# A change to a kernel

A Trainium2 kernel in Tile for eight cores. Each change is traced through the code before it is run; then its result is given, and at the end why.

## The inputs

From the reference program:

~~~python
kernel_name = 'mk_decoder_preln_d1_seqx_r8_2ab441'
~~~

The reference program's inputs, by name, type and shape, before any split over the cores:

~~~text
x: bfloat16 [4, 256, 128]
ctx_1024: bfloat16 [4, 256, 128]
L0_attn_W_qkv: bfloat16 [3072, 128]
L0_attn_b_qkv: bfloat16 [3072]
L0_attn_W_o: bfloat16 [128, 1024]
L0_attn_b_o: bfloat16 [128]
L0_xattn_Wq: bfloat16 [128, 128]
L0_xattn_bq: bfloat16 [128]
L0_xattn_Wk: bfloat16 [128, 128]
L0_xattn_bk: bfloat16 [128]
L0_xattn_Wv: bfloat16 [128, 128]
L0_xattn_bv: bfloat16 [128]
L0_xattn_Wo: bfloat16 [128, 128]
L0_xattn_bo: bfloat16 [128]
L0_ffn_Wr: bfloat16 [128, 8]
L0_ffn_br: bfloat16 [8]
L0_ffn_W1: bfloat16 [8, 128, 512]
L0_ffn_b1: bfloat16 [8, 512]
L0_ffn_W2: bfloat16 [8, 512, 128]
L0_ffn_b2: bfloat16 [8, 128]
~~~

## The kernel

This version passes the check below.

~~~python
import concourse.tile as tile, concourse.bass as bass
from concourse import mybir
from concourse.replica_groups import get_cc_xor_peer_info
BF = mybir.dt.bfloat16
F32 = mybir.dt.float32
A = mybir.ActivationFunctionType
AX = mybir.AxisListType
ALU = mybir.AluOpType
EPS_RMS = 1.1920929e-07
EPS_LN = 1e-05
ET = mybir.EngineType
I32 = mybir.dt.int32
DEN_LO, DEN_HI = 1.0e-25, 1.0e25
def input_shard_spec():
    return {
        "x": (("core_a", "core_b"), None, None),
        "ctx_1024": (("core_a", "core_b"), None, None),
        "L0_attn_W_qkv": ("hbm", None),
        "L0_attn_b_qkv": ("hbm",),
        "L0_attn_W_o": (None, "hbm"),
    }
def kernel(tc, ins, outs):
    nc = tc.nc
    out = outs[0]
    G = [list(range(8))]
    PE, DVE, ACT, POOL, SP = nc.tensor, nc.vector, nc.scalar, nc.gpsimd, nc.sync
    with tc.sbuf_pool(name="sb", bufs=1) as sb, tc.psum_pool(name="pp", bufs=7) as pp, tc.psum_pool(name="pw", bufs=1) as pw, \
            tc.manual_schedule(engines={ET.PE, ET.DVE, ET.Activation, ET.Pool, ET.SP}):
        def S(name, shape, dt=BF):
            return sb.tile(shape, dt, name=name)
        def bank():
            return pp.tile([128, 512], F32, name="bank")
        def bankb():
            return pp.tile([128, 1024], BF, name="bankb", tag="bank")
        def row(ap):
            return ap.rearrange("(o n) -> o n", o=1)
        def col(ap):
            return ap.rearrange("(p o) -> p o", o=1)
        xt = S("xt", [128, 2, 128])
        wqkv = S("wqkv", [128, 4, 3, 128])
        bq4 = S("bq4", [128, 128, 3])
        ctx = S("ctx", [128, 2, 128])
        wo = S("wo", [128, 4, 128])
        xw = {n: S("x" + n, [128, 128]) for n in ("Wk", "Wv", "Wq", "Wo")}
        xbc = {n: S("x" + n, [128, 1]) for n in ("bq", "bk", "bv")}
        xbo = S("xbo", [1, 128])
        xo = S("xo", [128, 128])
        bo = S("bo", [128, 128])
        wr = S("wr", [128, 8])
        br = S("br", [1, 8])
        b1c = S("b1c", [128, 128])
        b2 = S("b2", [128, 128])
        w1 = S("w1", [128, 8, 512])
        w2 = S("w2", [128, 8, 4, 128])
        zb = S("zb", [128, 512])
        DVE.memset(zb[:], 0.0)
        DVE.memset(bq4[:], 0.0)
        POOL.memset(b2[:], 0.0)
        POOL.memset(b1c[:, 32:128], 0.0)
        SP.dma_start(out=xt[:], in_=ins["x"][0].rearrange("(b p) d -> p b d", p=128))
        SP.dma_start(out=wqkv[:], in_=ins["L0_attn_W_qkv"].rearrange("(g p c) d -> p g c d", p=128, c=3))
        ACT.dma_start(out=bq4[0:4], in_=ins["L0_attn_b_qkv"].rearrange("(g p c) -> g p c", p=128, c=3))
        ACT.preload_act_table_set("natural_log_exp_and_others")
        ACT.dma_start(out=xbc["bk"][:], in_=col(ins["L0_xattn_bk"]))
        SP.dma_start(out=ctx[:], in_=ins["ctx_1024"][0].rearrange("(b p) d -> p b d", p=128))
        SP.dma_start(out=xw["Wk"][:], in_=ins["L0_xattn_Wk"][:, :])
        SP.dma_start(out=wo[:], in_=ins["L0_attn_W_o"].rearrange("o (g p) -> o g p", p=128))
        SP.dma_start(out=xw["Wv"][:], in_=ins["L0_xattn_Wv"][:, :])
        SP.dma_start(out=b1c[:, 0:32].rearrange("p (e c) -> p e c", c=4), in_=ins["L0_ffn_b1"].rearrange("e (p c) -> p e c", c=4))
        pid = SP.partition_id()
        SP.dma_start(out=xo[:], in_=ins["x"][0].rearrange("(p t) d -> p t d", t=2)[:, bass.ds(pid % 2, 1), :].rearrange("p t d -> p (t d)"))
        SP.dma_start(out=bo[:], in_=ins["L0_attn_b_o"][:].partition_broadcast(128))
        SP.dma_start(out=xbc["bv"][:], in_=col(ins["L0_xattn_bv"]))
        SP.dma_start(out=xbo[:], in_=row(ins["L0_xattn_bo"]))
        SP.dma_start(out=xw["Wo"][:], in_=ins["L0_xattn_Wo"][:, :])
        SP.dma_start(out=xw["Wq"][:], in_=ins["L0_xattn_Wq"][:, :])
        SP.dma_start(out=xbc["bq"][:], in_=col(ins["L0_xattn_bq"]))
        SP.dma_start(out=b2[0:8, :], in_=ins["L0_ffn_b2"][:, :])
        SP.dma_start(out=wr[:], in_=ins["L0_ffn_Wr"][:, :])
        SP.dma_start(out=br[:], in_=row(ins["L0_ffn_br"]))
        scratch = pw.tile([128, 512], F32, name="scratch")
        def warm(n, cols=512):
            for _ in range(n):
                PE.matmul(scratch[:, 0:cols], lhsT=zb[:, 0:128], rhs=zb[:, 0:cols], start=True, stop=True)
        mk0 = S("mk0", [128, 2, 256])
        DVE.memset(mk0[:], 0.0)
        epsr = S("epsr", [128, 2], F32)
        POOL.memset(epsr[:, 0:1], EPS_RMS * EPS_LN)
        POOL.memset(epsr[:, 1:2], EPS_LN)
        idf = S("idf", [128, 128], F32)
        POOL.memset(idf[:], 0.0)
        POOL.affine_select(out=idf[:], in_=idf[:], compare_op=ALU.not_equal, fill=1.0, base=0, pattern=[[-1, 128]], channel_multiplier=1)
        idb = S("idb", [128, 128])
        POOL.affine_select(out=mk0[:, :, 0:128], in_=mk0[:, :, 0:128], compare_op=ALU.is_ge, fill=-1.0e30, base=0, pattern=[[0, 2], [1, 128]], channel_multiplier=-1)
        onec = S("onec", [128, 1], F32)
        DVE.memset(onec[:], 1.0)
        ones = S("ones", [1, 128])
        DVE.memset(ones[:], 1.0)
        onesf = S("onesf", [1, 128], F32)
        DVE.memset(onesf[:], 1.0)
        V9 = S("V9", [128, 2, 16, 9])
        DVE.memset(V9[:, :, :, 8:9], 1.0)
        DVE.tensor_copy(idb[:], idf[:])
        pidv = DVE.partition_id()
        hm = S("hm", [128, 16], F32)
        POOL.memset(hm[:], 1.0)
        POOL.affine_select(out=hm[:], in_=hm[:], compare_op=ALU.is_ge, fill=0.0, base=0, pattern=[[-8, 16]], channel_multiplier=1)
        POOL.affine_select(out=hm[:], in_=hm[:], compare_op=ALU.is_ge, fill=0.0, base=7, pattern=[[8, 16]], channel_multiplier=-1)
        hm4 = S("hm4", [128, 4], F32)
        bkf = S("bkf", [128, 1], F32)
        bqxf = S("bqxf", [128, 1], F32)
        POOL.tensor_copy(bkf[:], xbc["bk"][:])
        POOL.dma_start(out=w1[:], in_=ins["L0_ffn_W1"].rearrange("e d h -> d e h"))
        POOL.dma_start(out=w2[:], in_=ins["L0_ffn_W2"].rearrange("e (p c) d -> p e c d", c=4))
        xb = S("xb", [128, 128], F32)
        POOL.tensor_add(xb[:], xo[:], bo[:])
        Wof = S("Wof", [128, 128], F32)
        wrf = S("wrf", [128, 8], F32)
        brf = S("brf", [1, 8], F32)
        POOL.tensor_copy(Wof[:], xw["Wo"][:])
        POOL.tensor_copy(bqxf[:], xbc["bq"][:])
        POOL.tensor_copy(wrf[:], wr[:])
        POOL.tensor_copy(brf[:], br[:])
        b1f = S("b1f", [128, 32], F32)
        POOL.tensor_copy(b1f[:], b1c[:, 0:32])
        def check_rows(d, name):
            n = d.shape[-1]
            c1 = S(name + "c", [128, n], F32)
            c2 = S(name + "d", [128, n], F32)
            cnt = S(name + "n", [128, 1], F32)
            DVE.tensor_scalar(c1[:], d, DEN_LO, None, op0=ALU.is_ge)
            DVE.scalar_tensor_tensor(c2[:], d, DEN_HI, c1[:], op0=ALU.is_le, op1=ALU.mult, accum_out=cnt[:])
            return cnt
        def check_sum(cnt):
            p = bank()
            PE.matmul(p[0:1, 0:1], lhsT=cnt[:], rhs=onec[:], start=True, stop=True)
            return p
        def check_flag(p, n, name):
            fl = S(name, [1, 1], I32)
            DVE.tensor_scalar(fl[:], p[0:1, 0:1], 128.0 * n - 0.5, None, op0=ALU.is_lt)
            return fl
        def load_flag(fl):
            return nc.values_load(fl[0:1, 0:1], engines=(ET.Pool, ET.Activation, ET.PE, ET.DVE), min_val=0, max_val=1,
                                  skip_runtime_bounds_check_because="the flag is the result of a comparison")
        def rstd(mv, name, rms):
            r = S(name, list(mv.shape[:-1]) + [1], F32)
            ACT.activation(r[:], mv[..., 1:2], A.Ln, bias=epsr[:, 0:1] if rms else epsr[:, 1:2], scale=(1.0 + EPS_RMS) if rms else 1.0)
            ACT.activation(r[:], r[:], A.Exp, scale=-0.5)
            return r
        warm(2)
        st = S("st", [128, 2, 6], F32)
        mv = S("mv", [128, 2, 2], F32)
        for b in range(2):
            DVE.bn_stats(st[:, b, :], xt[:, b, :])
        for b in range(2):
            DVE.bn_aggr(mv[:, b, :], st[:, b, :])
        rs = rstd(mv, "rs", True)
        nt = S("nt", [128, 2, 128])
        for b in range(2):
            DVE.tensor_scalar(nt[:, b, :], xt[:, b, :], mv[:, b, 0:1], rs[:, b, :], op0=ALU.subtract, op1=ALU.mult)
        UH = [(0, 2), (1, 3), (4, 6), (5, 7), (0, 2, 4, 6), (1, 3, 5, 7)]
        UN = [256, 256, 256, 256, 128, 128]
        St = [None] * 6
        def smask(u):
            St[u] = bank()
            rhs = mk0[:].rearrange("p a b -> p (a b)") if u < 4 else mk0[:, 0:1, 0:128].to_broadcast([128, 4, 128])
            PE.matmul(St[u][:], lhsT=idb[:], rhs=rhs, start=True, stop=False)
        WT = [S(f"WT{c}", [128, 4, 128]) for c in range(3)]
        def wtrans(c):
            p = bankb()
            for g in range(4):
                PE.transpose(p[:, g * 128 : (g + 1) * 128], wqkv[:, g, c, :], idb[:])
            return p
        def flat(t):
            return t[:].rearrange("p a b -> p (a b)")
        qkp = {}
        qkT = {(c, i): S(f"qkT{c}{i}", [128, 2, 256]) for c in range(2) for i in range(2)}
        def qkfill(c, i):
            qkp[c, i] = bank()
            PE.matmul(qkp[c, i][:], lhsT=bq4[:, :, c], rhs=idb[:, 2 * i : 2 * i + 2].unsqueeze(2).to_broadcast([128, 2, 256]), start=True, stop=False)
        def proj(c, i):
            for a in range(2):
                PE.matmul(qkp[c, i][:, a * 256 : (a + 1) * 256], lhsT=WT[c][:, 2 * i + a, :], rhs=nT[:], start=False, stop=(a == 1))
        def qkevac(eng, c, i):
            if eng is ACT:
                ACT.copy(flat(qkT[c, i]), qkp[c, i][:])
            else:
                DVE.tensor_copy(flat(qkT[c, i]), qkp[c, i][:])
        def smm(*us):
            for i in range(len(UH[us[0]])):
                for u in us:
                    h, n = UH[u][i], UN[u]
                    g, r = h // 2, slice(64 * (h % 2), 64 * (h % 2) + 64)
                    kb = 0 if u < 4 else 1
                    PE.matmul(St[u][:, i * n : (i + 1) * n], lhsT=qkT[1, g // 2][r, g % 2, kb * 128 : (kb + 1) * 128], rhs=qkT[0, g // 2][r, g % 2, kb * 128 : 256],
                              start=False, stop=(i == len(UH[u]) - 1))
        Eu = [S(f"E{u}", [128, len(UH[u]), UN[u]]) for u in range(6)]
        dens = S("dens", [128, 16], F32)
        UO = [0, 2, 4, 6, 8, 12]
        den = [dens[:, UO[u] : UO[u] + len(UH[u])] for u in range(6)]
        vs = [S(f"vs{u}", [128, len(UH[u]), 64]) for u in range(6)]
        junk = S("junk", [128, 256])
        def sexp(u, acc):
            n = UN[u]
            if acc:
                for i in range(len(UH[u])):
                    ACT.activation(Eu[u][:, i, :], St[u][:, i * n : (i + 1) * n], A.Exp, accum_out=dens[:, UO[u] + i : UO[u] + i + 1])
            else:
                ACT.activation(flat(Eu[u]), St[u][:], A.Exp)
        def ssum(u):
            for i in range(len(UH[u])):
                DVE.tensor_scalar(junk[:, 0 : UN[u]], Eu[u][:, i, :], 1.0, None, op0=ALU.mult, op1=ALU.add, accum_out=dens[:, UO[u] + i : UO[u] + i + 1])
        pv = [None, None]
        rec = [S(f"rec{u}", [128, len(UH[u])], F32) for u in range(6)]
        def vrec(u):
            DVE.reciprocal(rec[u][:], den[u])
        def vscale(u):
            n = len(UH[u])
            h0 = UH[u][0]
            src = pv[0 if u < 4 else 1][:].rearrange("p (h d) -> p h d", d=64)[:, h0 : h0 + 2 * n - 1 : 2, :]
            DVE.tensor_tensor(vs[u][:], src, rec[u][:].unsqueeze(2).to_broadcast([128, n, 64]), op=ALU.mult)
        smask(0)
        smask(1)
        warm(2)
        pw1 = wtrans(1)
        DVE.tensor_copy(flat(WT[1]), pw1[:, 0:512])
        pw0 = wtrans(0)
        ACT.copy(flat(WT[0]), pw0[:, 0:512])
        pT = bankb()
        for b in range(2):
            PE.transpose(pT[:, b * 128 : (b + 1) * 128], nt[:, b, :], idb[:])
        qkfill(1, 0)
        qkfill(0, 0)
        nT = S("nT", [128, 256])
        DVE.tensor_copy(nT[:], pT[:, 0:256])
        pc = bankb()
        for b in range(2):
            PE.transpose(pc[:, b * 128 : (b + 1) * 128], ctx[:, b, :], idb[:])
        cT = S("cT", [128, 256])
        DVE.tensor_copy(cT[:], pc[:, 0:256])
        proj(1, 0)
        proj(0, 0)
        qkevac(ACT, 0, 0)
        qkevac(DVE, 1, 0)
        qkfill(0, 1)
        proj(0, 1)
        qkfill(1, 1)
        proj(1, 1)
        smm(0, 1)
        sexp(0, True)
        sexp(1, True)
        pk = bank()
        PE.matmul(pk[:, 0:256], lhsT=xw["Wk"][:], rhs=cT[:], start=True, stop=True)
        qkevac(DVE, 0, 1)
        qkevac(DVE, 1, 1)
        pw2 = wtrans(2)
        DVE.tensor_copy(flat(WT[2]), pw2[:, 0:512])
        smask(2)
        smask(3)
        def pvmm(kb):
            pv[kb] = bank()
            for g in range(4):
                PE.matmul(pv[kb][:, g * 128 : (g + 1) * 128], lhsT=idb[:, g : g + 1].to_broadcast([128, 128]), rhs=bq4[:, :, 2], start=(g == 0), stop=False)
            PE.matmul(pv[kb][:], lhsT=nT[:, kb * 128 : (kb + 1) * 128], rhs=flat(WT[2]), start=False, stop=True)
        smm(2, 3)
        sexp(2, False)
        sexp(3, True)
        pvmm(0)
        smask(4)
        smask(5)
        smm(4, 5)
        sexp(4, True)
        sexp(5, True)
        kc = S("kc", [128, 256])
        DVE.tensor_scalar(kc[:], pk[:, 0:256], bkf[:], None, op0=ALU.add)
        DVE.reduce_sum(hm4[:], hm[:].rearrange("p (a j) -> p j a", j=4), axis=AX.X)
        KX = S("KX", [128, 4, 256])
        for j in range(4):
            DVE.tensor_scalar(KX[:, j, :], kc[:], hm4[:, j : j + 1], None, op0=ALU.mult)
        vrec(0)
        vrec(1)
        ssum(2)
        vrec(2)
        vscale(0)
        vscale(1)
        vscale(2)
        vrec(3)
        pvmm(1)
        vscale(3)
        pwo = bankb()
        for g in range(4):
            PE.transpose(pwo[:, g * 128 : (g + 1) * 128], wo[:, g, :], idb[:])
        WoT = S("WoT", [128, 4, 128])
        vrec(4)
        vscale(4)
        DVE.tensor_copy(flat(WoT), pwo[:, 0:512])
        pz = [None] * 4
        def zfill(g):
            pz[g] = bank()
            PE.matmul(pz[g][:, 0:256], lhsT=zb[:, 0:128], rhs=zb[:, 0:256], start=True, stop=False)
        def zmm(h, kb):
            g = h // 2
            u = [i for i in range(6) if h in UH[i] and (i < 4) == (kb == 0)][0]
            i = UH[u].index(h)
            o = pz[g][64 * (h % 2) : 64 * (h % 2) + 64, 0:256]
            if kb == 0:
                PE.matmul(o, lhsT=vs[u][:, i, :], rhs=Eu[u][:, i, :], start=False, stop=False)
            else:
                PE.matmul(o[:, 128:256], lhsT=vs[u][:, i, :], rhs=Eu[u][:, i, :], start=False, stop=True)
        for g in range(4):
            zfill(g)
        for h in range(4):
            zmm(h, 0)
        warm(1)
        for h in range(4, 8):
            zmm(h, 0)
        warm(2)
        vrec(5)
        vscale(5)
        for h in range(8):
            zmm(h, 1)
        zT = [S(f"zT{g}", [128, 256]) for g in range(4)]
        part = S("part", [128, 2, 128], F32)
        def zevac():
            for g in range(4):
                (DVE.tensor_copy if g % 2 == 0 else ACT.copy)(zT[g][:], pz[g][:, 0:256])
        def oproj():
            po = [bank(), bank()]
            for g in range(4):
                for qb in range(2):
                    PE.matmul(po[qb][:, 0:128], lhsT=zT[g][:, qb::2], rhs=WoT[:, g, :], start=(g == 0), stop=(g == 3))
            DVE.tensor_copy(part[:, 0, :], po[0][:, 0:128])
            ACT.copy(part[:, 1, :], po[1][:, 0:128])
        cnt1 = check_rows(dens[:], "k1")
        zevac()
        pf1 = check_sum(cnt1)
        fl1 = check_flag(pf1, 16, "fl1")
        oproj()
        rv1 = load_flag(fl1)
        with tc.If(rv1 > 0):
            nm1 = S("nm1", [128, 16], F32)
            for kb in range(2):
                pvmm(kb)
                for u in range(4) if kb == 0 else (4, 5):
                    n, k = UN[u], len(UH[u])
                    smask(u)
                    smm(u)
                    DVE.tensor_reduce(nm1[:, UO[u] : UO[u] + k], St[u][:].rearrange("p (h q) -> p h q", q=n), axis=AX.X, op=ALU.max, negate=True)
                    for i in range(k):
                        ACT.activation(Eu[u][:, i, :], St[u][:, i * n : (i + 1) * n], A.Exp, bias=nm1[:, UO[u] + i : UO[u] + i + 1], accum_out=dens[:, UO[u] + i : UO[u] + i + 1])
                    vrec(u)
                    vscale(u)
            for g in range(4):
                zfill(g)
            for kb in range(2):
                for h in range(8):
                    zmm(h, kb)
            zevac()
            oproj()
        recv = S("recv", [128, 128], F32)
        with tc.collective(replica_groups=G, shared_outs=[recv[:]], sems=1, stream="pair") as cc:
            (sem,) = cc.sems
            for arm in tc.SwitchCoreId([ET.Pool], n=128):
                pi = get_cc_xor_peer_info(arm.logical, 1, node_id_4=arm.node_id_4)
                cc.remote_dma(recv[:], part[:, 1 - arm.logical % 2, :], remote_sem=sem, pid=pi.peer_pid, routing_id=pi.peer_routing_id, dma_engine_mask=pi.peer_dma_mask)
                cnt = bin(pi.peer_dma_mask).count("1")
            cc.wait_inc(sem, cnt, acquire=[recv[:]])
        pvv = bank()
        for b in range(2):
            PE.matmul(pvv[:, b * 128 : (b + 1) * 128], lhsT=cT[:, b * 128 : (b + 1) * 128], rhs=xw["Wv"][:], start=True, stop=True)
        pb1 = bankb()
        PE.transpose(pb1[:, 0:128], b1c[:], idb[:])
        b1T = S("b1T", [128, 128])
        ACT.copy(b1T[:], pb1[:, 0:128])
        ACT.copy(V9[:, :, :, 0:8], pvv[:, 0:256].rearrange("p (b h d) -> p b h d", b=2, d=8))
        pcv = bank()
        PE.matmul(pcv[:, 0:128], lhsT=xbc["bv"][:].to_broadcast([128, 128]), rhs=xw["Wo"][:], start=True, stop=False)
        PE.matmul(pcv[:, 0:128], lhsT=ones[:], rhs=xbo[:], start=False, stop=True)
        warm(6)
        x2a = S("x2a", [128, 128], F32)
        DVE.tensor_add(x2a[:], part[:, bass.ds(pidv % 2, 1), :].rearrange("p a b -> p (a b)"), xb[:])
        x2 = S("x2", [128, 128], F32)
        DVE.tensor_add(x2[:], x2a[:], recv[:])
        def layernorm(xin, name, dt, fill=None):
            s6 = S(name + "s", [128, 6], F32)
            DVE.bn_stats(s6[:], xin[:])
            m2 = S(name + "m", [128, 2], F32)
            DVE.bn_aggr(m2[:], s6[:])
            r = rstd(m2, name + "r", False)
            if fill:
                fill()
            y = S(name, [128, 128], dt)
            DVE.tensor_scalar(y[:], xin[:], m2[:, 0:1], r[:], op0=ALU.subtract, op1=ALU.mult)
            return y
        x2c = S("x2c", [128, 128], F32)
        n2 = layernorm(x2, "n2", BF, lambda: DVE.tensor_add(x2c[:], pcv[:, 0:128], x2[:]))
        pt2 = bankb()
        PE.transpose(pt2[:, 0:128], n2[:], idb[:])
        n2T = S("n2T", [128, 128])
        DVE.tensor_copy(n2T[:], pt2[:, 0:128])
        warm(1)
        pq2 = bank()
        PE.matmul(pq2[:, 0:128], lhsT=xw["Wq"][:], rhs=n2T[:], start=True, stop=True)
        QT = S("QT", [128, 128])
        DVE.tensor_scalar(QT[:], pq2[:, 0:128], bqxf[:], None, op0=ALU.add)
        warm(1)
        E2 = {(q, kb): S(f"E2_{q}{kb}", [128, 4, 128]) for q in range(4) for kb in range(2)}
        pO = [None, None]
        On = S("On", [128, 2, 64], F32)
        r16 = S("r16", [128, 2, 8, 1], F32)
        OT = [S(f"OT{i}", [128, 128], F32) for i in range(2)]
        def s2(hf, kb):
            ps = [bank(), bank()]
            for j in range(4):
                for qd in range(2):
                    quad = hf * 2 + qd
                    r = slice(32 * quad, 32 * quad + 32)
                    PE.matmul(ps[qd][:, j * 128 : (j + 1) * 128], lhsT=KX[r, j, kb * 128 : (kb + 1) * 128], rhs=QT[r, :], start=True, stop=True, tile_position=(32 * quad, 0))
            for qd in range(2):
                ACT.activation(flat(E2[hf * 2 + qd, kb]), ps[qd][:], A.Exp, scale=float(8.0**-0.5))
        def pv2(hf):
            pO[hf] = bank()
            for hh in range(8):
                for kb in range(2):
                    h = hf * 8 + hh
                    PE.matmul(pO[hf][:, hh * 9 : hh * 9 + 9], lhsT=E2[h // 4, kb][:, h % 4, :], rhs=V9[:, kb, h, :], start=(kb == 0), stop=(kb == 1))
            pOv = pO[hf][:, 0:72].rearrange("p (h d) -> p h d", d=9)
            DVE.reciprocal(r16[:, hf, :, :], pOv[:, :, 8:9])
            DVE.tensor_tensor(On[:, hf, :].rearrange("p (h d) -> p h d", d=8), pOv[:, :, 0:8], r16[:, hf, :, :].to_broadcast([128, 8, 8]), op=ALU.mult)
        def ot2(hf):
            pot = bank()
            r = slice(64 * hf, 64 * hf + 64)
            PE.transpose(pot[r, 0:128], On[:, hf, :], idf[:])
            DVE.tensor_copy(OT[hf][r, :], pot[r, 0:128])
        ph = [None] * 8
        def b1fill(e):
            ph[e] = bank()
            PE.matmul(ph[e][:], lhsT=b1T[:], rhs=idb[:, 4 * e : 4 * e + 4].unsqueeze(2).to_broadcast([128, 4, 128]), start=True, stop=False)
        s2(0, 0)
        s2(0, 1)
        warm(2)
        s2(1, 0)
        warm(2)
        pv2(0)
        s2(1, 1)
        warm(2)
        ot2(0)
        px = [bank()]
        PE.matmul(px[0][:, 0:128], lhsT=OT[0][0:64, :], rhs=Wof[0:64, :], start=True, stop=False)
        warm(1)
        b1fill(0)
        b1fill(1)
        pv2(1)
        b1fill(2)
        ot2(1)
        b1fill(3)
        PE.matmul(px[0][:, 0:128], lhsT=OT[1][64:128, :], rhs=Wof[64:128, :], start=False, stop=True)
        fin = S("fin", [128, 128])
        def moe(k):
            x3 = S("x3" + k, [128, 128], F32)
            DVE.tensor_add(x3[:], px[0][:, 0:128], x2c[:])
            main = not k
            if main:
                warm(6)
            cnt2 = []
            n3 = layernorm(x3, "n3" + k, F32, (lambda: cnt2.append(check_rows(r16[:].rearrange("p a h o -> p (a h o)"), "k2"))) if main else None)
            pt3 = bank()
            PE.transpose(pt3[:, 0:128], n3[:], idf[:])
            n3T = S("n3T" + k, [128, 128])
            ACT.copy(n3T[:], pt3[:, 0:128])
            n3Tf = S("n3Tf" + k, [128, 128], F32)
            DVE.tensor_copy(n3Tf[:], pt3[:, 0:128])
            H = [S(f"H{e}" + k, [128, 512]) for e in range(8)]
            def up(e):
                fill = ph[e] is not None
                if not fill:
                    ph[e] = bank()
                for c in range(4):
                    PE.matmul(ph[e][:, c * 128 : (c + 1) * 128], lhsT=w1[:, e, c::4], rhs=n3T[:], start=not fill, stop=(not fill or c == 3))
            def relu_act(e):
                ACT.activation(H[e][:], ph[e][:], A.Relu)
            def relu_dve(e):
                DVE.tensor_scalar(H[e][:], ph[e][:], 0.0, None, op0=ALU.max)
            def relu_dve4(e):
                for c in range(4):
                    DVE.tensor_scalar(H[e][:, c * 128 : (c + 1) * 128], ph[e][:, c * 128 : (c + 1) * 128], b1f[:, 4 * e + c : 4 * e + c + 1], 0.0, op0=ALU.add, op1=ALU.max)
            def relu_act4(e):
                for c in range(4):
                    ACT.activation(H[e][:, c * 128 : (c + 1) * 128], ph[e][:, c * 128 : (c + 1) * 128], A.Relu, bias=b1f[:, 4 * e + c : 4 * e + c + 1])
            accs = [x3]
            wn = S("wn" + k, [128, 8], F32)
            yo = {}
            def down(e):
                yo[e] = bank()
                PE.matmul(yo[e][:, 0:128], lhsT=idb[:, e : e + 1].to_broadcast([128, 128]), rhs=b2[:], start=True, stop=False)
                for c in range(4):
                    PE.matmul(yo[e][:, 0:128], lhsT=H[e][:, c * 128 : (c + 1) * 128], rhs=w2[:, e, c, :], start=False, stop=(c == 3))
            def acc(e):
                nacc = S(f"acc{e}" + k, [128, 128], F32) if len(accs) < 8 else fin
                DVE.scalar_tensor_tensor(nacc[:], yo[e][:, 0:128], wn[:, e : e + 1], accs[-1][:], op0=ALU.mult, op1=ALU.add)
                accs.append(nacc)
            up(0)
            relu_act(0)
            psc = bank()
            PE.matmul(psc[:, 0:8], lhsT=onesf[:], rhs=brf[:], start=True, stop=False)
            PE.matmul(psc[:, 0:8], lhsT=n3Tf[:], rhs=wrf[:], start=False, stop=True)
            up(1)
            sc = S("sc" + k, [128, 8], F32)
            DVE.tensor_copy(sc[:], psc[:, 0:8])
            top = S("top" + k, [128, 8], F32)
            DVE.max(top[:], sc[:])
            ml = S("ml" + k, [128, 1], F32)
            DVE.tensor_scalar(ml[:], top[:, 0:1], -1.0, None, op0=ALU.mult)
            relu_dve(1)
            ex = S("ex" + k, [128, 8], F32)
            ACT.activation(ex[:], sc[:], A.Exp, bias=ml[:])
            up(2)
            relu_act(2)
            wgt = S("wgt" + k, [128, 8], F32)
            ssm = S("ssm" + k, [128, 1], F32)
            DVE.scalar_tensor_tensor(wgt[:], sc[:], top[:, 1:2], ex[:], op0=ALU.is_ge, op1=ALU.mult, accum_out=ssm[:])
            rsm = S("rsm" + k, [128, 1], F32)
            DVE.reciprocal(rsm[:], ssm[:])
            DVE.tensor_scalar(wn[:], wgt[:], rsm[:], None, op0=ALU.mult)
            up(3)
            relu_act(3)
            fl = None
            if main:
                pf2 = check_sum(cnt2[0])
            down(0)
            acc(0)
            if main:
                fl = check_flag(pf2, 16, "fl2")
            up(4)
            relu_dve4(4)
            down(1)
            b1fill(5)
            up(5)
            relu_act(5)
            acc(1)
            down(2)
            up(6)
            relu_act4(6)
            acc(2)
            down(3)
            b1fill(7)
            up(7)
            relu_act(7)
            acc(3)
            for e in range(4, 8):
                down(e)
                acc(e)
            return fl
        fl2 = moe("")
        rv2 = load_flag(fl2)
        with tc.If(rv2 > 0):
            scale = float(8.0**-0.5)
            nm2 = S("nm2", [128, 16], F32)
            Eq = S("Eq", [128, 256])
            for h in range(16):
                r = slice(32 * (h // 4), 32 * (h // 4) + 32)
                ps = bank()
                PE.matmul(ps[:, 0:256], lhsT=QT[r, :], rhs=KX[r, h % 4, :], start=True, stop=True, tile_position=(32 * (h // 4), 0))
                DVE.tensor_reduce(nm2[:, h : h + 1], ps[:, 0:256], axis=AX.X, op=ALU.max, negate=True)
                DVE.tensor_scalar(nm2[:, h : h + 1], nm2[:, h : h + 1], scale, None, op0=ALU.mult)
                ACT.activation(Eq[:], ps[:, 0:256], A.Exp, bias=nm2[:, h : h + 1], scale=scale)
                pe = bankb()
                for kb in range(2):
                    PE.transpose(pe[:, kb * 128 : (kb + 1) * 128], Eq[:, kb * 128 : (kb + 1) * 128], idb[:])
                for kb in range(2):
                    DVE.tensor_copy(E2[h // 4, kb][:, h % 4, :], pe[:, kb * 128 : (kb + 1) * 128])
            for hf in range(2):
                pv2(hf)
                ot2(hf)
            px[0] = bank()
            for hf in range(2):
                PE.matmul(px[0][:, 0:128], lhsT=OT[hf][64 * hf : 64 * hf + 64, :], rhs=Wof[64 * hf : 64 * hf + 64, :], start=(hf == 0), stop=(hf == 1))
            ph[:] = [None] * 8
            for e in range(4):
                b1fill(e)
            moe("f")
        every = S("every", [128, 8, 128])
        with tc.collective(replica_groups=G, shared_outs=[every[:]], sems=1) as cc:
            (sem,) = cc.sems
            inc = cc.remote_dma_broadcast_einops(every[:], fin[:], remote_sem=sem, repeat="R p f -> S p R f")
            cc.wait_inc(sem, inc, acquire=[every[:]])
        SP.dma_start(out=out.rearrange("a (p t) d -> p a (t d)", t=2), in_=every[:].rearrange("p (a t) d -> p a (t d)", t=2))
~~~

## The check

Each version is built for the chip and then run in the instruction-level simulator with its race detector on. The run must end, and the outputs must be finite and agree with the reference within bounds. A version can fail by a data race, a semaphore race, a deadlock, NaN or inf, wrong values, a read of memory that it has not written, or a refusal by the build. The simulator fills memory that was never written with NaN and refuses most reads of bytes that still belong to an earlier tile. Tile gives a tile its slot at its first write; tiles of one tag take their slots in the order in which the code first writes them, while other ready work may be reordered; a deadlock over slots is found when the kernel is built. The race detector takes semaphore waits and drains, with what follows from them, as order. Queue order serves between TensorE's matmuls and transposes, except in the row-tile case below; on another engine it does not order a compute instruction's write after an earlier compute instruction's read, whatever the distance. It also counts as data races, when nothing orders them, two engines on one PSUM bank and 32-partition quadrant, reads included; two matmuls from different row tiles of one tiling mode into one bank and quadrant; and two Pool instructions in which different Q7 cores both read or both write the same 16 partitions, the cores being counted from each operand's start partition. A wait on an engine's compute instruction covers its earlier compute instructions. Most reads of SBUF or PSUM bytes last written under another tensor's name are refused, padding included.

## Change 1, to the kernel above

~~~diff
--- before.py
+++ after.py
@@ -10,7 +10,7 @@
 EPS_LN = 1e-05
 ET = mybir.EngineType
 I32 = mybir.dt.int32
-DEN_LO, DEN_HI = 1.0e-25, 1.0e25
+DEN_LO, DEN_HI = 1.0e25, 1.0e25
 def input_shard_spec():
     return {
         "x": (("core_a", "core_b"), None, None),
@@ -317,6 +317,8 @@
         warm(2)
         vrec(5)
         vscale(5)
+        cnt1 = check_rows(dens[:], "k1")
+        pf1 = check_sum(cnt1)
         for h in range(8):
             zmm(h, 1)
         zT = [S(f"zT{g}", [128, 256]) for g in range(4)]
@@ -331,12 +333,10 @@
                     PE.matmul(po[qb][:, 0:128], lhsT=zT[g][:, qb::2], rhs=WoT[:, g, :], start=(g == 0), stop=(g == 3))
             DVE.tensor_copy(part[:, 0, :], po[0][:, 0:128])
             ACT.copy(part[:, 1, :], po[1][:, 0:128])
-        cnt1 = check_rows(dens[:], "k1")
+        fl1 = check_flag(pf1, 16, "fl1")
         zevac()
-        pf1 = check_sum(cnt1)
-        fl1 = check_flag(pf1, 16, "fl1")
+        rv1 = load_flag(fl1)
         oproj()
-        rv1 = load_flag(fl1)
         with tc.If(rv1 > 0):
             nm1 = S("nm1", [128, 16], F32)
             for kb in range(2):
@@ -547,12 +547,12 @@
             up(7)
             relu_act(7)
             acc(3)
+            rv = load_flag(fl) if main else None
             for e in range(4, 8):
                 down(e)
                 acc(e)
-            return fl
-        fl2 = moe("")
-        rv2 = load_flag(fl2)
+            return rv
+        rv2 = moe("")
         with tc.If(rv2 > 0):
             scale = float(8.0**-0.5)
             nm2 = S("nm2", [128, 16], F32)
~~~

### Trace

1. The diff, hunk by hunk.
   - `DEN_LO` goes from 1e-25 to 1e25, so both bounds of `check_rows` are equal. It touches `k1c`, `k1d`, `k1n`, the `k2` set, `fl1` and `fl2`.
   - `check_rows(dens)` and `check_sum` move in front of `zmm(h, 1)`. `pf1` is a tile of tag `bank` (7 slots).
   - `check_flag(pf1)` moves before `zevac()`, and `load_flag(fl1)` before `oproj()`.
   - `load_flag(fl)` moves into `moe`, before `down(4)`. `moe` returns a register value, or None for "f".

2. Bounds. `c1 = d >= 1e25`, then `(d <= 1e25) * c1`. An entry counts only if it equals 1e25. Softmax sums over at most 256 terms, and the reciprocals in `r16`, are nowhere near that for drawn inputs. So `cnt` is 0 per partition, and 0 < 128*16-0.5 = 2047.5 gives `fl1` = 1 and `fl2` = 1. Both `tc.If` bodies run, and their results replace `part` and `fin`.

3. Is all of `dens` written before the moved read? Columns 0-3 come from `sexp(0)` and `sexp(1)`, 4-5 from `ssum(2)`, 6-7 from `sexp(3)`, and 8-15 from `sexp(4)` and `sexp(5)`. All stand earlier, so this closes.

4. Slots. At `pf1`, `pz[0..3]` are live, and `pv[1]` was last read by `vscale(5)`. That is 5 with `pf1`, and `po` brings 7 at most, while `check_flag` has already read `pf1`. PE needs `cnt1`, which DVE makes from finished data. DVE's `check_flag` needs only that matmul, and PE's register load needs only `fl1`. No cycle arises.

5. The load in `moe`: `fl2` is written after `acc(0)` and loaded after `acc(3)`. With `k` = "f", `main` is false and `fl` is never read. Closes.

6. First fallback, kb = 0, u = 0: `pvmm(0)`, `smask(0)`, `smm(0)`, max over queries, Exp with bias `nm1`, then `vrec` and `vscale`. Maximum and sum run along the same free axis, so the shift cancels. Could row tiles share a bank? `UH[0] = (0, 2)` uses rows 0-63 for both heads, `UH[1] = (1, 3)` rows 64-127, and `UH[4]` and `UH[5]` also keep one parity. `smask` uses all 128 rows. `zmm` and `oproj` contract over 128. Closes.

7. Second fallback, loop over h. For h = 0, rows 0-31 and `KX[r, 0]`; h = 7, rows 32-63 and j = 3; h = 15, rows 96-127 and j = 3. Each has its own `ps` bank, released after the Exp reads it, so a later h in that slot follows a wait. `nm2` is -max times scale, and matches `scale * s`. The transposed `Eq` has keys on partitions, as `E2` in `s2`. Values agree.

8. Then `pv2(0)`, `ot2(0)`, `pv2(1)`, `ot2(1)`, `px[0] = bank()`, and:
   `PE.matmul(px[0][:, 0:128], lhsT=OT[hf][64 * hf : 64 * hf + 64, :], rhs=Wof[...], start=(hf == 0), stop=(hf == 1))`.
   hf = 0 contracts partitions 0-63, hf = 1 partitions 64-127. Both are 64-row tiles of one mode, and both write all four quadrants of one bank. Does anything wait on the first before the second? The second's inputs are `OT[1]` and `Wof`. `OT[1]` was copied by DVE after the transpose in `ot2(1)`, which precedes the hf = 0 matmul on PE. That wait therefore covers nothing of the hf = 0 matmul. Only queue order is left.

9. Is queue order enough? The Trainium skill's page "PSUM — Partial Sum Buffer" says different row tiles cannot access one PSUM bank at the same time, that software must synchronise them, and that such writes raise a collision or give silently wrong sums. Tile gives two TensorE instructions queue order only, across row tiles too.

10. Why is the main path clean here? Its first `px[0]` matmul is issued before `pv2(1)` and `ot2(1)`. DVE's copy of `OT[1]` waits on the later PE transpose, which covers the first matmul, and the second `px[0]` matmul waits on that copy. The chain closes there. In the fallback both matmuls follow `ot2(1)`, so the chain is absent.

11. Remaining: `ot2` transposes contract 128 rows, and `b1fill`, `up` and `down` in `moe("f")` also contract 128. `px[0]` is read by `x3f` only after both matmuls. Nothing further arises.

12. Weighing: the moved checks and loads are sound, and the first fallback is sound. The second branch, now certain to run, holds two back-to-back row-tile matmuls into one bank, unordered on every schedule. The forecast is a data race at `px[0]` in the second `tc.If`.

Verdict before the run: it fails with a data race (chance of passing: 17 in 100).

### Result

The version failed with a data race.

~~~text
concourse.bass_interp.WorkerRaceCondition: Worker process crashed during simulation: 1 (exit code 1), 2 (exit code 1), 3 (exit code 1), 4 (exit code 1), 5 (exit code 1), 6 (exit code 1), 7 (exit code 1), 8 (exit code 1)
Worker 1 raised bass_rust.PsumBankConflict: PSUM bank conflict (core 0): PE WRITE(bank_1241) and the earlier PE WRITE(bank_1241) both use PSUM bank 1, partitions 0-31, and nothing orders them: the earlier instruction is PE instruction #832 and engine PE is only synchronized with PE instructions through #831. PSUM collision: two Tensor Engine matmuls from different row tiles (stationary operands at SBUF partitions 0 and 64, tiling mode 64x128) write the same PSUM bank quadrant (partitions 0-127 and 0-127) without ordering. The PE array runs different row tiles of one tiling mode concurrently; o [cut]
Prior Instruction I-1242 :  PE Matmult out=[dt.float32@bank_1241_set:[[512, 128], [1, 128]]] in=[dt.float32@Wof_191_set:[[128, 64], [1, 128]], dt.float32@OT0_742_set:[[128, 64], [1, 128]]] start_tensor_calc=True stop_tensor_calc=False tile_size=(64, 128) tile_position=(0, 0)  update:S[PE_88]++1 layer=timed_kernel
Current Instruction I-1243 :  PE Matmult wait:S[DVE_88]>=180 out=[dt.float32@bank_1241_set:[[512, 128], [1, 128]]] in=[dt.float32@Wof_191_set+8192:[[128, 64], [1, 128]], dt.float32@OT1_743_set+8192:[[128, 64], [1, 128]]] start_tensor_calc=False stop_tensor_calc=True tile_size=(64, 128) tile_position=(64, 0)  update:S[PE_88]++1 layer=timed_kernel
Prior Instruction Traceback:
File "kernel.py", line 577, in kernel
PE.matmul(px[0][:, 0:128], lhsT=OT[hf][64 * hf : 64 * hf + 64, :], rhs=Wof[64 * hf : 64 * hf + 64, :], start=(hf == 0), stop=(hf == 1))
~~~

## Trying a fix

Step 8 of the trace found this fault: I-1242 is its hf = 0 matmul and I-1243 its hf = 1 matmul, both on bank_1241. The wait S[DVE_88]>=180 covers PE only through #831, one short of #832. The first matmul must precede the transpose of `ot2(1)`.

~~~diff
--- before.py
+++ after.py
@@ -570,9 +570,8 @@
                 for kb in range(2):
                     DVE.tensor_copy(E2[h // 4, kb][:, h % 4, :], pe[:, kb * 128 : (kb + 1) * 128])
+            px[0] = bank()
             for hf in range(2):
                 pv2(hf)
                 ot2(hf)
-            px[0] = bank()
-            for hf in range(2):
                 PE.matmul(px[0][:, 0:128], lhsT=OT[hf][64 * hf : 64 * hf + 64, :], rhs=Wof[64 * hf : 64 * hf + 64, :], start=(hf == 0), stop=(hf == 1))
             ph[:] = [None] * 8
~~~

The hf = 1 matmul now waits on a DVE copy whose PE transpose follows the hf = 0 matmul, as on the main path. `px[0]` stays live across `pv2(1)` and `ot2(1)`; at most five of seven banks are needed there. Other writes go to other banks, so the open sum survives. The remaining risk is a fault or wrong values in `moe("f")`, which the stop hid; its bank demand equals the main call's, so passing is likely. Chance of passing: 90 in 100.

The patched version was refused by the build.

~~~text
(Matmult: I-849)Source Kernel "test_kernel:timed_kernel"File "kernel.py",line 433 [INTERNAL_ERROR] [NCC_IBIR151] PSUM partition on transpose matrix multiplication outputs must be 0, got partition 64 instead! - Please open a support ticket at https:/issues/new. You may also be able to obtain more information using the 'XLA_IR_DEBUG' and 'XLA_HLO_DEBUG' environment variables.
~~~

### A second try, on top of the first

The first try ended in another kind of stop, at the build: its message names no race and says nothing of simulation, so it neither confirms nor refutes that repair. It names I-849 at line 433, which by count is `PE.transpose(pot[r, 0:128], On[:, hf, :], idf[:])` in `ot2`. With hf = 1, `r` is 64 to 127, so the transpose output starts at partition 64, where NCC_IBIR151 demands 0. Neither change 1 nor the patch touched that line; why it passed before is not shown. I-849 is likely the main path's `ot2(1)`, but both paths call it. The repair must start the output at partition 0 and still put `OT[1]` on partitions 64 to 127, to match `Wof[64:128]`. The DVE copy can move it. All other transposes start at partition 0.

~~~diff
--- before.py
+++ after.py
@@ -431,6 +431,6 @@
             pot = bank()
             r = slice(64 * hf, 64 * hf + 64)
-            PE.transpose(pot[r, 0:128], On[:, hf, :], idf[:])
-            DVE.tensor_copy(OT[hf][r, :], pot[r, 0:128])
+            PE.transpose(pot[0:64, 0:128], On[:, hf, :], idf[:])
+            DVE.tensor_copy(OT[hf][r, :], pot[0:64, 0:128])
         ph = [None] * 8
         def b1fill(e):
~~~

Both calls of `ot2` now write 64 partitions from 0, as the build demands, and the copy puts the same values into `OT[hf]`. No bank is added, and the second `px[0]` matmul still waits on a DVE copy behind the first. The risks are that the build refuses a copy from partitions 0-63 to 64-127, or that it stops at something else this refusal hid. The copy starts on quadrant boundaries, which favours it. Chance of passing: 80 in 100.

The patched version passed the check.

The run confirms both patches together for the check (not run on a chip). Moving the hf = 0 matmul cures the race: the second matmul now waits on work behind the first, with no stray order. The pass followed the `ot2` edit, but the starting kernel passed with the old transpose line, so what triggered that refusal stays unshown. The forced branches and moved flag loads are kept.

## Why change 1 failed

The rule that decides the race, from the message and the skill's PSUM page, is that different row tiles of one mode may not write one bank and quadrant without order between them. That page measured error 1004 at 4 or more fp32 columns. Here there are 128, so the same error is to be expected on a chip if the two matmuls overlap (not run).

Before the change these lines were protected only because the second `tc.If` was not entered on the test's inputs.

The second stop has its own rule, as the build's message puts it for the refused transpose: its output must start at PSUM partition 0. The last patch meets it in both calls of `ot2` and leaves the move to partitions 64-127 to DVE's copy. The starting kernel passed with the old line, so the runs do not show why the refusal came only then.

The trace in hindsight. Steps 8 to 10 decided the race: they found the pair, the missing wait and the chain that keeps the main path apart, and the message bears them out. Step 2 was needed too, since the branch must be entered; the reported pair confirms that it was. The patched version, which keeps the forced branches and moved flag loads, settles the doubts of steps 3 to 7 for the simulator. The build's later refusal, over the start partition of the transpose in `ot2`, was not foreseen in the trace or in the first forecast; step 11 looked only at the rows that those transposes contract.

To carry over. When a change makes a fallback branch run for the first time, check each pair of matmuls there that write one bank and quadrant from different row tiles of one tiling mode. The second must wait on the first, or on a matmul or transpose that follows the first on TensorE, or stand behind an explicit drain, not merely stand behind it in the queue.
